# A change to a kernel

A Trainium2 kernel in raw Bass. Each change is traced through the code before it is run; then its result is given, and at the end why.

## The inputs

From the reference program:

~~~python
kernel_name = 'mk_xattn_ffn_d2_seqx_r4_fa2ed1'
~~~

The reference program's inputs, by name, type and shape:

~~~text
x: float32 [4, 1024, 256]
ctx_768: float32 [4, 77, 192]
mask_BxS2_bk0: bool [4, 77]
mask_BxS2_bf1: bool [4, 77]
L0_xattn_ln_x_g: float32 [192]
L0_xattn_ln_x_b: float32 [192]
L0_xattn_ln_l_g: float32 [256]
L0_xattn_ln_l_b: float32 [256]
L0_xattn_qn_g: float32 [64]
L0_xattn_kn_g: float32 [64]
L0_xattn_Wq: float32 [256, 256]
L0_xattn_Wkv: float32 [512, 192]
L0_xattn_Wlkv: float32 [512, 256]
L0_xattn_Wo: float32 [256, 256]
L0_xattn_bo: float32 [256]
L0_ffn_router_w: float32 [8, 256]
L0_ffn_w1: float32 [8, 1024, 256]
L0_ffn_b1: float32 [8, 1024]
L0_ffn_w2: float32 [8, 256, 1024]
L0_ffn_b2: float32 [8, 256]
L1_xattn_Wq: float32 [256, 256]
L1_xattn_Wk: float32 [192, 256]
L1_xattn_Wv: float32 [192, 256]
L1_xattn_Wo: float32 [256, 256]
L1_ffn_gate_w: float32 [256, 8]
L1_ffn_w1: float32 [8, 256, 512]
L1_ffn_w2: float32 [8, 256, 512]
L1_ffn_w3: float32 [8, 512, 256]
~~~

## The kernel

This version passes the check below. Parts that the changes do not touch are left out, as marked.

~~~python
from contextlib import ExitStack
import concourse.bass as bass
from concourse import mybir
F32 = mybir.dt.float32
F16 = mybir.dt.float16
I32 = mybir.dt.int32
U32 = mybir.dt.uint32
U8 = mybir.dt.uint8
ALU = mybir.AluOpType
ACT = mybir.ActivationFunctionType
AX = mybir.AxisListType
P = 128
B = 4
S = 1024
T = B * S // P
TB = S // P
D = 256
DC = 192
M = 77
# ... lines 20 to 22 left out
MASKED = -1e30
# ... lines 24 to 27 left out
E = 8
# ... lines 29 to 32 left out
class Mem:
    def __init__(self, nc, stack):
        self.nc, self.stack, self.own = nc, stack, []
    def sb(self, name, shape, dt=F32):
        return self.stack.enter_context(self.nc.sbuf_tensor(name, shape, dt))
    def ps(self, name, shape, dt=F32):
        return self.stack.enter_context(self.nc.psum_tensor(name, shape, dt))
    def sem(self, name):
        handle = self.nc.alloc_semaphore(name=name)
        self.own.append(handle)
        return handle
# ... lines 44 to 49 left out
def setup(nc, mem, g):
    g.x = mem.sb("x_sb", [P, T, D])
    g.ident = mem.sb("ident", [P, P])
    g.ident16 = mem.sb("ident16", [P, P], F16)
    g.ones = mem.sb("ones", [P, P])
    g.neghalf = mem.sb("neghalf", [P, 64])
    g.ctxT = mem.sb("ctxT", [P, 2, B, MP])
    g.stats = mem.sb("stats", [P, T, 6])
    g.mean = mem.sb("mean", [P, T])
    g.rstd = mem.sb("rstd", [P, T])
    g.gain = mem.sb("gain", [P, HD0])
    g.shift = mem.sb("shift", [P, B + 1])
    g.expert = mem.sb("expert", [1, NT], I32)
    g.slot_token = mem.sb("slot_token", [P, NT * C], U32)
    g.slot_weight = mem.sb("slot_weight", [P, NT * C])
    g.cleared = mem.sem("cleared")
    g.marked = mem.sem("marked")
# ... lines 67 to 81 stand in the diff
        ve = m.sb("ve_c", [M, B])
        rstd = m.sb("rstd_c", [M, B])
# ... lines 84 to 99 left out
        v_step, p_step = m.sem("c_v_step"), m.sem("c_p_step")
        t_done, ev, kv_done, sq_done = m.sem("c_t_done"), m.sem("c_ev"), m.sem("c_kv"), m.sem("c_sq")
        x_step, ld_next = m.sem("c_x"), m.sem("ld_next")
        hi_done, kt_done, kt_ev = m.sem("c_hi"), m.sem("c_ktd"), m.sem("c_ktev")
# ... lines 104 to 153 left out
        def _(pool):
            pool.memset(g.blank[:], 0.0).then_inc(g.marked, 1)
            pool.memset(g.ident[:], 0.0).then_inc(p_step, 1)
            pool.memset(g.ident16[:], 0.0).then_inc(p_step, 1)
            pool.memset(g.ones[:], 1.0).then_inc(g.consts, 1)
            pool.memset(g.neghalf[:], -0.5).then_inc(g.consts, 1)
            pool.wait_ge(p_step, 2)
# ... lines 161 to 163 left out
            pool.wait_ge(g.consts, 4)
            pool.wait_ge(v_step, 9)
# ... lines 166 to 173 stand in the diff
        def _(dve):
            def token_rows(t0, t1):
                if t0 == 0:
                    dve.wait_ge(g.x_in, 16 * B)
                for t in range(t0, t1):
                    dve.bn_stats(g.stats[:, t, :], g.x[:, t, :]).then_inc(x_step, 1)
            dve.wait_ge(ld_ctx, 16)
            for b in range(B):
                dve.bn_stats(stats[:, b, :], ctx[:, b, :]).then_inc(v_step, 1)
            dve.wait_ge(v_step, 4)
            for b in range(B):
                dve.bn_aggr(mv[:, b, :], stats[:, b, :]).then_inc(v_step, 1)
            dve.wait_ge(v_step, 8)
            dve.tensor_scalar(ve[:], mv[:, :, 1], LN_EPS, None, ALU.add).then_inc(v_step, 1)
            dve.wait_ge(p_step, 3)
            for b in range(B):
                dve.tensor_scalar(zc[:, b, :], ctx[:, b, :], mv[:, b, 0:1], rstd[:, b:b + 1],
                                  ALU.subtract, ALU.mult).then_inc(v_step, 1)
            token_rows(0, T // 2)
            dve.wait_ge(sq_done, 1)
            dve.tensor_reduce(ss[:], sq[:].rearrange("p b (h d) -> p (b h) d", d=HD0), AX.X,
                              ALU.add).then_inc(v_step, 1)
            dve.wait_ge(v_step, 14)
# ... lines 197 to 203 stand in the diff
                              kv[:, :, 0:D].rearrange("p b (h d) -> p b h d", d=HD0),
                              rn[:].rearrange("p (b h o) -> p b h o", b=B, o=1).to_broadcast([M, B, H0, HD0]),
                              ALU.mult).then_inc(v_step, 1)
            dve.wait_ge(ld_g, 16 * 7)
            dve.scalar_tensor_tensor(g.gain[:], gq[:], SCALE0, gk[:], ALU.mult, ALU.mult).then_inc(v_step, 1)
            dve.wait_ge(v_step, 17)
            dve.tensor_reduce(gabs[:], g.gain[:], AX.X, ALU.max, apply_absolute_value=True).then_inc(v_step, 1)
            dve.wait_ge(v_step, 18)
            dve.tensor_scalar(g.shift[:, B:B + 1], gabs[:], -float(HD0), None, ALU.mult).then_inc(v_step, 1)
            dve.tensor_scalar(g.shift[0:M, 0:B], mask[:], 1.0, -MASKED, ALU.subtract, ALU.mult).then_inc(v_step, 1)
            dve.wait_ge(v_step, 20)
            dve.tensor_scalar(g.shift[0:M, 0:B], g.shift[0:M, 0:B], g.shift[0:M, B:B + 1], None,
                              ALU.add).then_inc(v_step, 1)
            dve.wait_ge(hi_done, 1)
            dve.tensor_tensor(khl[:, :, 1, :], kn[:], khl[:, :, 0, :], ALU.subtract).then_inc(v_step, 1)
            dve.wait_ge(v_step, 22)
        @block.tensor
        def _(pe):
# ... lines 222 to 238 left out
            pe.wait_ge(hi_done, 1)
            pe.wait_ge(v_step, 22)
            t16 = tr[:].bitcast(F16)
            for n in range(2):
                for h in range(B * H0):
# ... lines 244 to 265 stand in the diff
    STEPS = UNITS * KT
    EACH = TB * B // E
    with ExitStack() as st:
# ... lines 269 to 287 left out
        lo = m.ps("lower_banks", [P, 4, 512])
        mid = m.ps("middle_banks", [P, 2, 512])
        hi = m.ps("upper_banks", [P, 2, 512])
# ... lines 291 to 297 left out
        py = hi[:, 1, :].rearrange("p (c d) -> p c d", c=2)
        def y_bank(i):
            return py if i < 3 else pden.rearrange("p (c d) -> p c d", c=2)
        z_done, t1_done, e1_done, mm_done = m.sem("l_z"), m.sem("l_t1"), m.sem("l_e1"), m.sem("l_mm")
        sq_done, v_ev, ss_done, rn_done, qk_done = m.sem("l_sq"), m.sem("l_v"), m.sem("l_ss"), m.sem("l_rn"), m.sem("l_qk")
        hi_done, lo_done, t3_done, e3_act, e3_dve = m.sem("l_hi"), m.sem("l_lo"), m.sem("l_t3"), m.sem("l_e3a"), m.sem("l_e3v")
# ... lines 304 to 306 left out
        o_done, y_done, x_done, st_done = m.sem("a_o"), m.sem("a_y"), m.sem("a_x"), m.sem("a_st")
# ... lines 308 to 312 left out
        def _(sp):
            sp.wait_ge(g.marked, 1)
            for spare, done in zip(g.spare, w_kept):
# ... lines 316 to 321 stand in the diff
                sp.dma_start(raw[:, j % 2:j % 2 + 1, :].rearrange("p o (k n) -> p (o k) n", k=fetched.shape[1]), fetched
                             ).then_inc(w_ld[j % 2], 16)
# ... lines 324 to 327 left out
            def x_rows(b):
                sp.wait_ge(x_done, UNITS * (b + 1))
                sp.dma_start(g.rows[0][b * S:(b + 1) * S, :].rearrange("(t p) d -> p t d", p=P),
                             g.x[:, b * TB:(b + 1) * TB, :]).then_inc(g.x_home, 16)
            fetch(0)
            fetch(1)
            for j in range(TB * B):
                keep(j)
                if j + 2 < TB * B:
                    fetch(j + 2)
# ... lines 338 to 344 stand in the diff
            return P if k < TB else M
        LAG = 4
        def pipeline(stages):
            for s in range(-1, TB + LAG):
# ... lines 349 to 534 left out
        def sum_up(dve, b, n):
# ... lines 536 to 543 left out
            else:
                dve.wait_ge(acc_done, TB * (UNITS * b + u) + k - 1)
                r = rows(k)
                dve.tensor_tensor(acc[0:r, u % 2], acc[0:r, u % 2], pr[0:r, n % 4], ALU.add).then_inc(acc_done, 1)
        @block.gpsimd
        def _(pool):
            def root(t, i):
                pool.wait_ge(ss_done, 2 * t + 2)
                pool.tensor_tensor(rn[:, i, :], ss[:, i, :], g.neghalf[:, 0:2 * H0], ALU.pow).then_inc(rn_done, 1)
                pool.wait_ge(z_done, t + 1)
                xt = g.x[:, bass.ds(t, 1), :].rearrange("p o d -> p (o d)")
                pool.tensor_tensor(xt, xt, bo[:], ALU.add).then_inc(bo_done, 1)
            with pool.Fori(0, B) as b:
                pool.wait_ge(mm_done, b * TB + 1)
                pool.tensor_copy(cshift[:], g.shift[0:M, bass.ds(b, 1)]).then_inc(vc_done, 1)
                pool.tensor_copy(v[0:M, TB, :], g.vctx[:, bass.ds(b, 1), :].rearrange("p o d -> p (o d)")).then_inc(vc_done, 1)
# ... lines 560 to 565 stand in the diff
                t, i = first + l, l % 2
                if l >= 2:
                    dve.wait_ge(t1_done, t - 1)
                dve.tensor_scalar(z[:, i:i + 1, :], g.x[:, bass.ds(t, 1), :], g.mean[:, bass.ds(t, 1)],
                                  g.rstd[:, bass.ds(t, 1)], ALU.subtract, ALU.mult).then_inc(z_done, 1)
            def sums(first, l):
                t, i = first + l, l % 2
                dve.wait_ge(sq_done, t + 1)
                dve.tensor_reduce(ss[:, i, :], sq[:, i, :].rearrange("p (h d) -> p h d", d=HD0), AX.X,
                                  ALU.add).then_inc(ss_done, 1)
                dve.wait_ge(ss_done, 2 * t + 1)
                dve.tensor_scalar(ss[:, i, :], ss[:, i, :], 1.0 / HD0, RMS_EPS ** 2, ALU.mult, ALU.max).then_inc(ss_done, 1)
# ... lines 578 to 603 left out
            def residual(b, half):
                dve.wait_ge(bo_done, TB * b + TB)
                for r in range(2):
# ... lines 607 to 609 left out
                    dve.tensor_tensor(xt, xt, y_bank(i), ALU.add).then_inc(x_done, 1)
                    dve.wait_ge(x_done, UNITS * b + i + 1)
                    for c in range(2):
                        t = bass.ds(b * TB + 2 * i + c, 1)
                        dve.bn_stats(g.stats[:, t, :], g.x[:, t, :]).then_inc(st_done, 1)
            def weight_low(b, q):
                dve.wait_ge(w_hi, TB * b + q + 1)
                dve.scalar_tensor_tensor(split[:, q % 2, 1, :], raw[:, q % 2, :], WS, split[:, q % 2, 0, :],
                                         ALU.mult, ALU.subtract).then_inc(w_lo, 1)
            def body(b, more):
                first = b * TB
# ... lines 621 to 626 stand in the diff
                    if u > 0 and k == 2:
# ... lines 628 to 632 left out
                if more:
# ... lines 634 to 640 left out
            dve.wait_ge(st_done, T)
# ... lines 642 to 644 left out
C = 2
NT = (2 * B * S + E * (C * P - 1)) // (C * P)
SLOTS = NT * C * P
# ... lines 648 to 653 stand in the diff
    first = 0
    for home in g.homes:
# ... lines 656 to 662 stand in the diff
    SETS = COLS // WAYS
# ... lines 664 to 678 stand in the diff
        ecol = m.sb(nm("ecol"), [P, NT])
        lanes = m.sb(nm("lanes"), [P, P])
        blocks = m.sb(nm("blocks"), [P, NT * C])
# ... lines 682 to 706 stand in the diff
        def _(sp):
            def store(b):
# ... lines 709 to 715 stand in the diff
                if 1 + b < AHEAD:
                    bring_home(sp, g, layer, 1 + b)
            sp.wait_ge(stored, 16 * B)
# ... lines 719 to 728 stand in the diff
                    (rev[:], [[-1, E]], E, 0), (tiles[:], [[1, NT], [0, E]], 0, 0), (lanes[:], [[1, P]], 0, 0),
                    (blocks[:], [[P, NT * C]], 0, 0), (spare[:], [[0, NT], [P, C]], B * S, 1),
                    (ids[:], [[0, 2], [P, T]], -B * S, 1)):
                pool.iota(out, pattern=pattern, base=start, channel_multiplier=by_row,
# ... lines 733 to 739 stand in the diff
                    pe.wait_ge(ev, t - 1)
                for k in range(2):
# ... lines 742 to 750 stand in the diff
            for t in range(1, T):
# ... lines 752 to 762 stand in the diff
                    pe.wait_ge(lane_dve if n % 2 else lane_act, n // 2 + 1)
                    pe.wait_ge(block_done, 2 * n + 2)
                pe.matmul(pinv[:, 0:2 * NT * C], lane_hot[n % 2][:, w, :], block_hot[n % 2][:, w].rearrange("p h n -> p (h n)"),
                          start=(c == 0), stop=(c == COLS - 1)).then_inc(inv_done, 1)
        @block.scalar
        def _(act):
            def copy_out(t):
                act.wait_ge(t_done, t + 1)
                if t >= 2:
                    act.wait_ge(lg_done, t - 1)
                act.copy(zTs[:, t % 2], pz[t % 2][:, 0:2, :]).then_inc(ev, 1)
            def token_high(t):
# ... lines 775 to 788 stand in the diff
                for w in range(WAYS):
                    c = n * WAYS + w
                    last = act.activation(apart[:, w, :], lanes[:], ACT.Abs,
                                          bias=lane[:].rearrange("p k t -> p (k t)")[:, c:c + 1])
                last.then_inc(apart_done, 1)
                act.wait_ge(apart_done, n // 2 + 1)
# ... lines 795 to 802 stand in the diff
        def _(dve):
            def center(t):
                if t >= R:
                    dve.wait_ge(t_done, t - R + 1)
                dve.tensor_scalar(z[:, t % R, :], g.x[:, t, :], g.mean[:, t:t + 1], g.rstd[:, t:t + 1],
                                  ALU.subtract, ALU.mult).then_inc(z_done, 1)
            def token_low(t):
# ... lines 810 to 886 stand in the diff
            def per_lane(x, width):
                return x[:].rearrange("p (o n) -> p o n", o=1).to_broadcast([P, WAYS, width])
            def same_block(n):
                if n >= 2:
                    dve.wait_ge(inv_done, WAYS * (n - 1))
                dve.tensor_tensor(block_hot[n % 2][:, :, 0, :], per_lane(blocks, NT * C), per_column(block_of, n, NT * C),
                                  ALU.is_equal).then_inc(same_done, 1)
                if n % 2:
                    dve.tensor_tensor(lane_hot[1][:], per_lane(lanes, P), per_column(place, n, P), ALU.is_equal
# ... lines 896 to 909 stand in the diff
            step(dve.tensor_copy(g.expert[:], ecol[0:1, :]))
# ... lines 911 to 919 stand in the diff
    NU = 8
# ... lines 921 to 924 left out
    SPLIT = 1 + KINDS * E // 2
    with ExitStack() as st:
        m = Mem(nc, st)
        nm = g.name
        zt = m.sb(nm("zt"), [P, 2, C, 2 * D], F16)
        zTs = m.sb(nm("zTt"), [P, 2, 4, C * P], F16)
        h32 = m.sb(nm("h32"), [P, 2, 2, C * P])
        gt = m.sb(nm("g32"), [P, 2, 2, C * P]) if layer else None
# ... lines 933 to 940 left out
        py = [m.ps(nm(f"pyt{i}"), [P, 2, D]) for i in range(C)]
        ld = [m.sem(nm(f"zld{i}")) for i in range(2)]
# ... lines 943 to 953 left out
        hi_done, lo_done, dn_done, yev = m.sem(nm("hid")), m.sem(nm("lod")), m.sem(nm("dn")), m.sem(nm("yev"))
# ... lines 955 to 1073 left out
        def steps(eng, body):
# ... lines 1075 to 1091 left out
        def _(act):
            if layer == 0:
                act.wait_ge(w_kept[0], 16)
            def body(i, s, early):
# ... lines 1096 to 1111 left out
                def high(q):
# ... lines 1113 to 1118 left out
                    src = gt if layer else h32
# ... lines 1120 to 1127 left out
        def _(dve):
# ... lines 1129 to 1133 left out
            def hidden(i, s, early):
# ... lines 1135 to 1146 left out
                src = gt if layer else h32
# ... lines 1148 to 1151 left out
            def result(i, s, half, early):
# ... lines 1153 to 1158 left out
                for c in range(C):
                    share = g.slot_weight[:, bass.ds(C * i + c, 1)]
# ... lines 1161 to 1200 left out
def attention1_context(nc, g, a, at):
    with ExitStack() as st:
        m = Mem(nc, st)
        wk = m.sb("wk1", [P, 2, D])
# ... lines 1205 to 1213 left out
        ld, pool_done, mm_done, v_step, v_ev = m.sem("k_ld"), m.sem("k_pool"), m.sem("k_mm"), m.sem("k_v"), m.sem("k_vev")
# ... lines 1215 to 1256 left out
        def _(dve):
# ... lines 1258 to 1262 left out
            for hg in range(2):
                dve.scalar_tensor_tensor(kT[:, hg].rearrange("p b m -> p (b m)"), pk[:, hg, 0:B * M], SCALE1,
                                         mask[:].rearrange("p b m -> p (b m)"), ALU.mult, ALU.mult).then_inc(v_step, 1)
            dve.wait_ge(v_step, 4)
            dve.wait_ge(pool_done, 3)
            dve.tensor_reduce(odd[:], own[:].rearrange("p (r o) -> p o r", o=2), AX.X, ALU.add).then_inc(v_step, 1)
            dve.wait_ge(v_step, 5)
            for b in range(B):
                for hg in range(2):
                    dve.tensor_tensor(at.k[:, b, hg], kT[:, hg, b:b + 1, :].to_broadcast([P, 2, M]),
                                      odd[:].rearrange("p (o n) -> p o n", n=1).to_broadcast([P, 2, M]),
                                      ALU.mult).then_inc(kbd_done, 1)
            dve.wait_ge(kbd_done, 2 * B)
def attention1(nc, g, at):
    R = 4
# ... lines 1278 to 1283 stand in the diff
        zT = m.sb("zT1", [P, 2, P])
        qT = m.sb("qT1", [P, 2, P])
        s = m.sb("s1", [P, SLOT, H1, M])
        mx = m.sb("mx1", [P, SLOT, H1])
        sm = m.sb("sm1", [P, SLOT, H1])
# ... lines 1289 to 1293 left out
        stats = m.sb("stats1", [P, R, 6])
        mv = m.sb("mv1", [P, R, 2])
        ve = m.sb("ve1", [P, R])
        rstd = m.sb("rstd1", [P, R])
        psc = m.ps("psc1", [P, C, 512])
# ... lines 1299 to 1301 left out
        z_done, t_done, zT_ev, q_done, q_ev = (m.sem("b_" + n) for n in ("z", "t", "zTev", "q", "qev"))
        s_done, add_done, max_done, sub_done, e_done = (m.sem("b_" + n) for n in ("s", "add", "max", "sub", "e"))
        sum_done, r_done, n_done = (m.sem("b_" + n) for n in ("sum", "r", "n"))
        pt_done, pt_ev, v_done, o_done, o_ev, y_done, x_done, st_done = (
            m.sem("b_" + n) for n in ("pt", "ptev", "v", "o", "oev", "y", "x", "st"))
        seen, agg_done, ve_done, root_done = (m.sem("b_" + n) for n in ("seen", "agg", "ve", "root"))
        k_done = m.sem("b_k")
        ld = [m.sem(f"b_ld{i}") for i in range(2)]
        recycle(nc, g, m)
        block = st.enter_context(nc.Block())
        def steps(eng, body):
# ... lines 1313 to 1318 left out
            for c in range(head, 2 * TB + LAG + 2):
                body((B - 2) * TB, B - 2, c, lambda x: x < 2 * TB)
        @block.sync
        def _(sp):
            src = g.rows[0][0:B * S, :].rearrange("(t p) d -> p t d", p=P)
            for r in range(2):
                sp.dma_start(g.x[:, r:r + 1, :], src[:, r:r + 1, :]).then_inc(ld[r], 16)
            with sp.Fori(1, T // 2) as n:
                for r in range(2):
                    sp.wait_ge(ld[r], 16 * n)
                    sp.dma_start(g.x[:, bass.ds(2 * n + r, 1), :], src[:, bass.ds(2 * n + r, 1), :]).then_inc(ld[r], 16)
            for r in range(2):
                sp.wait_ge(ld[r], 16 * (T // 2))
            for b in range(B):
                sp.wait_ge(x_done, TB * (b + 1))
                sp.dma_start(g.rows[1][b * S:(b + 1) * S, :].rearrange("(t p) d -> p t d", p=P),
                             g.x[:, b * TB:(b + 1) * TB, :]).then_inc(g.x_home, 16)
        @block.tensor
        def _(pe):
            def body(base, b0, c, live):
                if live(c):
# ... lines 1340 to 1342 left out
                    pe.wait_ge(z_done, t + 1)
# ... lines 1344 to 1346 left out
                d = c - LAG
# ... lines 1348 to 1399 left out
        def _(act):
            def body(base, b0, c, live):
# ... lines 1402 to 1426 left out
                if live(c - 2):
                    i, t = (c - 2) % SLOT, base + c - 2
                    act.wait_ge(sub_done, t + 1)
                    act.activation(s[:, i], s[:, i], ACT.Exp).then_inc(e_done, 1)
            steps(act, body)
        def per_key(x):
            return x.rearrange("p (h o) -> p h o", o=1).to_broadcast([P, H1, M])
# ... lines 1434 to 1439 stand in the diff
                    pool.tensor_tensor(rstd[:, i:i + 1], ve[:, i:i + 1], g.neghalf[:, 0:1], ALU.pow).then_inc(root_done, 1)
                d = c - LAG
                if live(c - 3):
                    i = (c - 3) % SLOT
                    pool.wait_ge(r_done, base + c - 2)
                    pool.tensor_tensor(s[:, i], s[:, i], per_key(rs[:, i, :]), ALU.mult).then_inc(n_done, 1)
                if live(c - 1):
                    i = (c - 1) % SLOT
                    pool.wait_ge(max_done, base + c)
                    pool.tensor_tensor(s[:, i], s[:, i], per_key(mx[:, i, :]), ALU.subtract).then_inc(sub_done, 1)
            steps(pool, body)
        @block.vector
        def _(dve):
            def center(base, c):
# ... lines 1454 to 1456 left out
                i = c % R
                dve.wait_ge(root_done, t + 1)
                dve.tensor_scalar(z[:, c % 2:c % 2 + 1, :], g.x[:, bass.ds(t, 1), :], mv[:, i, 0:1],
                                  rstd[:, i:i + 1], ALU.subtract, ALU.mult).then_inc(z_done, 1)
            def variance(base, c):
                i = c % R
                dve.bn_aggr(mv[:, i, :], stats[:, i, :]).then_inc(agg_done, 1)
            def with_eps(base, c):
                t, i = base + c, c % R
                dve.wait_ge(agg_done, t + 1)
                dve.tensor_scalar(ve[:, i:i + 1], mv[:, i, 1:2], LN_EPS, None, ALU.add).then_inc(ve_done, 1)
            def tile_stats(base, b0, c):
                t = base + c
                dve.wait_ge(ld[c % 2], 16 * (TB // 2) * b0 + 16 * (c // 2) + 16)
# ... lines 1471 to 1476 stand in the diff
                        dve.wait_ge(pt_done, 4 * (t - SLOT) + 4)
                    dve.wait_ge(s_done, t + 1)
                    dve.tensor_tensor(s[:, i].rearrange("p (n j) m -> p n j m", n=C),
                                      psc[:, :, 0:4 * M].rearrange("p n (j m) -> p n j m", m=M),
                                      at.bias[:, bass.ds(b0 + (c - 1) // TB, 1), :].rearrange("p (n o) m -> p n o m", n=1)
                                      .to_broadcast([P, C, 4, M]), ALU.add).then_inc(add_done, 1)
                d = c - LAG - 1
                if live(d):
# ... lines 1485 to 1487 left out
                    dve.tensor_tensor(xt, xt, back[:, 0:D].rearrange("p (o d) -> p o d", o=1), ALU.add).then_inc(x_done, 1)
                    dve.wait_ge(x_done, t + 1)
                    dve.bn_stats(g.stats[:, bass.ds(t, 1), :], xt).then_inc(st_done, 1)
# ... lines 1491 to 1536 left out
def program(nc, a, out):
# ... lines 1538 to 1542 left out
    g.rows = [nc.dram_tensor("token_rows", [B * S + SPARE, D], F32, kind="Internal").ap(), out]
# ... lines 1544 to 1551 left out
    with ExitStack() as whole:
        mem = Mem(nc, whole)
        setup(nc, mem, g)
        with ExitStack() as st:
# ... lines 1556 to 1560 left out
            g.gl = m.sb("gl", [P, 2])
            g.bl = m.sb("bl", [P, 2])
# ... lines 1563 to 1576 stand in the diff
        with ExitStack() as st:
            m = Mem(nc, st)
# ... lines 1579 to 1585 left out
            attention1(nc, g, at)
        g.phase = "e1_"
# ... lines 1588 to 1594 stand in the diff
def kernel(**inputs):
# ... lines 1596 to 1604 left out
~~~

## The check

Each version is built for the chip and then run in the instruction-level simulator with its race detector on. The run must end, and the outputs must be finite and agree with the reference within bounds. A version can fail by a data race, a semaphore race, a deadlock, NaN or inf, wrong values, a read of memory that it has not written, or a refusal by the build. The simulator fills memory that was never written with NaN and refuses most reads of bytes that still belong to an earlier tile.

## Change 1, to the kernel above

~~~diff
--- before.py
+++ after.py
@@ -67,15 +67,15 @@
     g.x_in = mem.sem("x_in")
     g.consts = mem.sem("consts")
     g.stat_steps, g.stat_roots = mem.sem("stat_steps"), mem.sem("stat_roots")
-    g.stat_seen, g.stat_runs = 0, 1
+    g.stat_tmp = mem.sb("stat_tmp", [P, 4, T])
+    g.stat_ve = mem.sb("stat_ve", [P, T])
+    g.gw = mem.sb("gate_rows", [P, 2, 2, E])
     g.x_home = mem.sem("x_home")
     g.w_home = [mem.sem(f"w_home{i}") for i in range(2)]
 def attention0_inputs(nc, g, a):
     with ExitStack() as st:
         m = Mem(nc, st)
         ctx = m.sb("ctx", [M, B, DC])
-        tmp = m.sb("tok_tmp", [P, 4, T])
-        tok_ve = m.sb("tok_ve", [P, T])
         zc = m.sb("zc", [M, B, DC])
         stats = m.sb("stats_c", [M, B, 6])
         mv = m.sb("mv_c", [M, B, 2])
@@ -166,8 +166,7 @@
             pool.tensor_tensor(rstd[:], ve[:], g.neghalf[0:M, 0:B], ALU.pow).then_inc(p_step, 1)
             pool.wait_ge(v_step, 15)
             pool.tensor_tensor(rn[:], ss[:], g.neghalf[0:M, 0:B * H0], ALU.pow).then_inc(p_step, 1)
-            pool.wait_ge(g.stat_steps, 7)
-            pool.tensor_tensor(g.rstd[:], tok_ve[:], g.neghalf[:, 0:T], ALU.pow).then_inc(g.stat_roots, 1)
+            roots(pool, g, 1, 0, T)
             pool.wait_ge(g.stat_roots, 1)
             pool.wait_ge(p_step, 4)
         @block.vector
@@ -197,7 +196,7 @@
             dve.tensor_scalar(ss[:], ss[:], 1.0 / HD0, RMS_EPS ** 2, ALU.mult, ALU.max).then_inc(v_step, 1)
             token_rows(T // 2, T)
             dve.wait_ge(x_step, T)
-            summarise(dve, g, tmp, tok_ve, True)
+            summarise(dve, g, 1, 0, T, True)
             dve.wait_ge(p_step, 4)
             dve.wait_ge(sq_done, 2)
             dve.tensor_tensor(kn[:].rearrange("p (b h) d -> p b h d", b=B),
@@ -244,22 +243,25 @@
                     last = pe.transpose(t16[:, 2 * n + h // 8, (h % 8) * MP:(h % 8) * MP + M],
                                         khl[:, h, n:n + 2, :].rearrange("p o d -> p (o d)"), g.ident16[0:M, 0:M])
             last.then_inc(kt_done, 1)
-def summarise(dve, g, tmp, ve, twice):
-    seen = g.stat_seen
-    g.stat_seen += 7
-    stats, steps = g.stats, g.stat_steps
+def summarise(dve, g, run, t0, t1, twice):
+    seen = 7 * (run - 1)
+    tmp, ve = g.stat_tmp[:, :, t0:t1], g.stat_ve[:, t0:t1]
+    stats, steps = g.stats[:, t0:t1, :], g.stat_steps
     dve.tensor_tensor(tmp[:, 0, :], stats[:, :, 1], stats[:, :, 4], ALU.add).then_inc(steps, 1)
     dve.tensor_tensor(tmp[:, 1, :], stats[:, :, 1], stats[:, :, 4], ALU.subtract).then_inc(steps, 1)
     dve.tensor_tensor(tmp[:, 2, :], stats[:, :, 2], stats[:, :, 5], ALU.add).then_inc(steps, 1)
     dve.wait_ge(steps, seen + 3)
-    dve.tensor_scalar(g.mean[:], tmp[:, 0, :], 0.5, None, ALU.mult).then_inc(steps, 1)
+    dve.tensor_scalar(g.mean[:, t0:t1], tmp[:, 0, :], 0.5, None, ALU.mult).then_inc(steps, 1)
     dve.tensor_tensor(tmp[:, 3, :], tmp[:, 1, :], tmp[:, 1, :], ALU.mult).then_inc(steps, 1)
     dve.wait_ge(steps, seen + 5)
     dve.scalar_tensor_tensor(tmp[:, 0, :], tmp[:, 3, :], D / 4, tmp[:, 2, :], ALU.mult, ALU.add).then_inc(steps, 1)
     dve.wait_ge(steps, seen + 6)
     grow, eps = (1.0 + LN_EPS, LN_EPS ** 2) if twice else (1.0, LN_EPS)
-    dve.tensor_scalar(ve[:], tmp[:, 0, :], grow / D, eps, ALU.mult, ALU.add).then_inc(steps, 1)
-def attention0(nc, g):
+    dve.tensor_scalar(ve, tmp[:, 0, :], grow / D, eps, ALU.mult, ALU.add).then_inc(steps, 1)
+def roots(pool, g, run, t0, t1):
+    pool.wait_ge(g.stat_steps, 7 * run)
+    pool.tensor_tensor(g.rstd[:, t0:t1], g.stat_ve[:, t0:t1], g.neghalf[:, t0:t1], ALU.pow).then_inc(g.stat_roots, 1)
+def attention0(nc, g, a):
     HALF = S // 2
     KT = TB + 1
     UNITS = 4
@@ -316,6 +318,8 @@
                 sp.dma_start(spare.rearrange("(c p) d -> p c d", p=P), g.blank[:]).then_inc(done, 16)
             sp.dma_start(g.zrows[B * S:B * S + SPARE, :].rearrange("(c p) d -> p c d", p=P), g.blank[:].bitcast(F16)
                          ).then_inc(g.cleared, 16)
+            for i, gate in enumerate((a["routerT"], a["gate"])):
+                sp.dma_start(g.gw[:, i], gate.rearrange("(k p) e -> p k e", p=P)).then_inc(g.cleared, 16)
             def fetch(j):
                 src, first = g.pieces[0][j % EACH]
                 fetched = src(j // EACH)
@@ -338,7 +342,7 @@
                 if j >= TB and j % TB == 1:
                     x_rows(j // TB - 1)
             x_rows(B - 1)
-            sp.wait_ge(g.cleared, 16)
+            sp.wait_ge(g.cleared, 48)
             for i in range(2):
                 sp.wait_ge(w_kept[i], 16 * (TB * B // 2 + 1))
         def rows(k):
@@ -560,6 +564,7 @@
                 with pool.Fori(0, TB // 2) as n:
                     for i in range(2):
                         root(b * TB + 2 * n + i, i)
+            roots(pool, g, 2, 0, LAST)
         @block.vector
         def _(dve):
             def center(first, l):
@@ -621,6 +626,9 @@
                 pipeline([(lambda l: center(first, l), -1, 2), (lambda l: low(first, l), 3, 0),
                           (lambda l: norm(first, l), 2, 0), (lambda l: sums(first, l), 1, 0),
                           (lambda l: queries_out(first, l), 4, 0), (lambda l: l % 2 and weight_low(b, l // 2), 4, 0)])
+                if not more:
+                    dve.wait_ge(st_done, LAST)
+                    summarise(dve, g, 2, 0, LAST, False)
                 for n in range(STEPS):
                     u, k = divmod(n, KT)
                     sum_up(dve, b, n)
@@ -648,6 +656,8 @@
 PIECE = 1024
 SPARE = C * P
 AHEAD = 5
+AFTER = 2
+LAST = (B - 1) * TB
 def bring_home(eng, g, layer, e):
     if e > 0:
         eng.wait_ge(g.w_home[layer], 32 * e)
@@ -656,7 +666,7 @@
         n = home.shape[3]
         eng.dma_start(home[:, :, e, :], g.parts[layer][:, :, e, first:first + n]).then_inc(g.w_home[layer], 16)
         first += n
-def route(nc, g, layer, gate):
+def route(nc, g, layer):
     R = 4
     COLS = 2 * T
     WAYS = 8
@@ -664,15 +674,13 @@
     with ExitStack() as st:
         m = Mem(nc, st)
         nm = g.name
-        stat_tmp = m.sb(nm("stat_tmp"), [P, 4, T])
-        stat_ve = m.sb(nm("stat_ve"), [P, T])
         z = m.sb(nm("z"), [P, R, D])
         parts = g.x[:].bitcast(F16)
         lane_hot = [m.sb(nm(f"lane_hot{i}"), [P, WAYS, P]) for i in range(2)]
         block_hot = [m.sb(nm(f"block_hot{i}"), [P, WAYS, 2, NT * C]) for i in range(2)]
         apart = m.sb(nm("apart"), [P, WAYS, P])
         zTs = m.sb(nm("zTs"), [P, 2, 2, P])
-        gw = m.sb(nm("gw"), [P, 2, E])
+        gw = g.gw[:, layer]
         upper = m.sb(nm("upper"), [P, P])
         rev = m.sb(nm("rev"), [P, E])
         tiles = m.sb(nm("tiles"), [P, NT, E])
@@ -682,25 +690,26 @@
         spare = m.sb(nm("spare"), [P, NT * C])
         ids = m.sb(nm("ids"), [P, 2, T])
         lg, l2, oh0 = (m.sb(nm(f"r{i}"), [P, T, E]) for i in range(3))
-        oh1, wk, wk2, ex = (z[:, i, :].rearrange("p (t e) -> p t e", e=E) for i in range(4))
+        oh1, wk, wk2, ex = (lane_hot[0][:, 2 * i:2 * i + 2, :].rearrange("p w (t e) -> p (w t) e", e=E) for i in range(4))
         m0, m1, r0, e1, sm, den = (m.sb(nm(f"c{i}"), [P, T]) for i in range(6))
         slot, lane, place, block_of, low8, token, share = (m.sb(nm(f"s{i}"), [P, 2, T]) for i in range(7))
         sloti, lanei, low8i = (m.sb(nm(f"si{i}"), [P, 2, T], I32) for i in range(3))
         cnt, cumt, base = (m.sb(nm(f"e{i}"), [P, E]) for i in range(3))
+        passed = m.sb(nm("passed"), [P, T + 1, E])
         cnti, cntj = (m.sb(nm(f"ei{i}"), [P, E], I32) for i in range(2))
         pz = [m.ps(nm(f"pz{i}"), [P, 4, P]) for i in range(2)]
-        plg = m.ps(nm("plg"), [P, 512])
+        plg = [m.ps(nm(f"plg{i}"), [P, 512]) for i in range(2)]
         prk = m.ps(nm("prk"), [P, 512])
         ptot = m.ps(nm("ptot"), [P, 512])
         pinv = m.ps(nm("pinv"), [P, 512])
-        ld, z_done, hi_done, lo_done = m.sem(nm("ld")), m.sem(nm("z_")), m.sem(nm("hi")), m.sem(nm("lo"))
+        z_done, hi_done, lo_done = m.sem(nm("z_")), m.sem(nm("hi")), m.sem(nm("lo"))
+        chosen, shifted, lanes_known = (m.sem(nm(n)) for n in ("chosen", "shifted", "lanes_known"))
+        scanned = m.sem(nm("scanned"))
         t_done, ev, lg_done, p_step = m.sem(nm("t")), m.sem(nm("ev")), m.sem(nm("lg")), m.sem(nm("p"))
         v_step, ex_done, rk_done = m.sem(nm("v")), m.sem(nm("ex")), m.sem(nm("rk"))
         stored = m.sem(nm("stored"))
         apart_done, lane_act, lane_dve, same_done, block_done, inv_done = (
             m.sem(nm(n)) for n in ("apart", "lane_a", "lane_v", "same", "blk", "inv"))
-        summed, roots = g.stat_seen + 7, g.stat_runs
-        g.stat_runs += 2
         recycle(nc, g, m)
         block = st.enter_context(nc.Block())
         @block.sync
@@ -709,7 +718,6 @@
                 sp.wait_ge(lo_done, TB * (b + 1))
                 sp.dma_start(g.zrows[b * S:(b + 1) * S, :].rearrange("(t p) d -> p t d", p=P),
                              parts[:, b * TB:(b + 1) * TB, :]).then_inc(stored, 16)
-            sp.dma_start(gw[:], gate.rearrange("(k p) e -> p k e", p=P)).then_inc(ld, 16)
             bring_home(sp, g, layer, 0)
             for b in range(B):
                 store(b)
@@ -719,10 +727,8 @@
             sp.wait_ge(g.x_home, 16 * B * (layer + 1))
         @block.gpsimd
         def _(pool):
-            pool.wait_ge(g.stat_steps, summed)
-            for t0, t1 in ((0, 4), (4, T)):
-                pool.tensor_tensor(g.rstd[:, t0:t1], stat_ve[:, t0:t1], g.neghalf[:, t0:t1], ALU.pow
-                                   ).then_inc(g.stat_roots, 1)
+            roots(pool, g, 3 + 2 * layer, LAST, T)
+            pool.memset(passed[:, 0, :], 0.0).then_inc(p_step, 1)
             pool.affine_select(out=upper[:], in_=g.ones[:], compare_op=ALU.is_gt, fill=0.0, base=0,
                                pattern=[[1, P]], channel_multiplier=-1).then_inc(p_step, 1)
             for out, pattern, start, by_row in (
@@ -733,7 +739,6 @@
                           allow_small_or_imprecise_dtypes=True).then_inc(p_step, 1)
         @block.tensor
         def _(pe):
-            pe.wait_ge(ld, 16)
             def turn(t):
                 pe.wait_ge(z_done, t + 1)
                 if t >= 2:
@@ -742,9 +747,12 @@
                     last = pe.transpose(pz[t % 2][:, k, :], z[:, t % R, k * P:(k + 1) * P], g.ident[:])
                 last.then_inc(t_done, 1)
             def logits(t):
+                b, r = divmod(t, TB)
                 pe.wait_ge(ev, t + 1)
+                if b >= 2 and r == 0:
+                    pe.wait_ge(chosen, b - 1)
                 for k in range(2):
-                    last = pe.matmul(plg[:, t * E:(t + 1) * E], zTs[:, t % 2, k, :], gw[:, k, :],
+                    last = pe.matmul(plg[b % 2][:, r * E:(r + 1) * E], zTs[:, t % 2, k, :], gw[:, k, :],
                                      start=(k == 0), stop=(k == 1))
                 last.then_inc(lg_done, 1)
             turn(0)
@@ -752,11 +760,12 @@
                 turn(t)
                 logits(t - 1)
             logits(T - 1)
-            pe.wait_ge(p_step, 7)
-            pe.wait_ge(v_step, CHOSEN)
-            sel = z[:, 1, :]
-            pe.matmul(prk[:, 0:T * E], upper[:], sel, start=True, stop=True)
-            pe.matmul(ptot[:, 0:T * E], g.ones[:], sel, start=True, stop=True).then_inc(rk_done, 1)
+            pe.wait_ge(p_step, 8)
+            pe.wait_ge(chosen, B)
+            pe.matmul(prk[:, 0:T * E], upper[:], lane_hot[0][:, 2:4, :].rearrange("p w n -> p (w n)"), start=True, stop=False)
+            pe.wait_ge(scanned, E)
+            pe.matmul(prk[:, 0:T * E], g.ones[:], passed[:, 0:T, :].rearrange("p t e -> p (t e)"), start=False, stop=True)
+            pe.matmul(ptot[:, 0:E], g.ones[:], passed[:, T, :], start=True, stop=True).then_inc(rk_done, 1)
             for c in range(COLS):
                 n, w = divmod(c, WAYS)
                 if w == 0:
@@ -775,14 +784,19 @@
                 if t % TB == 0:
                     act.wait_ge(g.x_home, 16 * (B * layer + t // TB + 1))
                 act.copy(parts[:, t, 0:D], z[:, t % R, :]).then_inc(hi_done, 1)
+            def exponentials(b):
+                ts = slice(b * TB, (b + 1) * TB)
+                act.wait_ge(shifted, b + 1)
+                act.activation(ex[:, ts, :], l2[:, ts, :], ACT.Exp).then_inc(ex_done, 1)
+                act.activation(e1[:, ts], sm[:, ts], ACT.Exp).then_inc(ex_done, 1)
             for t in range(T):
                 copy_out(t)
                 token_high(t)
-            act.wait_ge(v_step, SHIFTED)
-            act.activation(ex, l2[:], ACT.Exp).then_inc(ex_done, 1)
-            act.activation(e1[:], sm[:], ACT.Exp).then_inc(ex_done, 1)
-            act.wait_ge(p_step, 7)
-            act.wait_ge(v_step, LANES)
+                if t >= TB and t % TB == AFTER + 2:
+                    exponentials(t // TB - 1)
+            exponentials(B - 1)
+            act.wait_ge(p_step, 8)
+            act.wait_ge(lanes_known, 1)
             for n in range(0, SETS, 2):
                 if n:
                     act.wait_ge(lane_act, n // 2)
@@ -795,8 +809,8 @@
                 if n:
                     act.wait_ge(inv_done, WAYS * (n - 1))
                 act.activation(lane_hot[0][:], apart[:], ACT.Relu, bias=g.ones[:, 0:1], scale=-1.0).then_inc(lane_act, 1)
-        def over_e(x):
-            return x.rearrange("p (t o) -> p t o", o=1).to_broadcast([P, T, E])
+        def over_e(x, n=T):
+            return x.rearrange("p (t o) -> p t o", o=1).to_broadcast([P, n, E])
         def over_t(x, n=T, p=P):
             return x.rearrange("p (o e) -> p o e", o=1).to_broadcast([p, n, E])
         @block.vector
@@ -810,77 +824,80 @@
                 dve.wait_ge(hi_done, t + 1)
                 dve.tensor_tensor(parts[:, t, D:2 * D], z[:, t % R, :], parts[:, t, 0:D], ALU.subtract
                                   ).then_inc(lo_done, 1)
-            summarise(dve, g, stat_tmp, stat_ve, False)
-            dve.wait_ge(g.stat_roots, roots + 1)
+            n = [0]
+            def step(ins):
+                n[0] += 1
+                ins.then_inc(v_step, 1)
+                dve.wait_ge(v_step, n[0])
+            def choose(b):
+                ts = slice(b * TB, (b + 1) * TB)
+                dve.wait_ge(lg_done, (b + 1) * TB)
+                step(dve.tensor_copy(lg[:, ts, :].rearrange("p t e -> p (t e)"), plg[b % 2][:, 0:TB * E]))
+                for src, top, oh in ((lg, m0, oh0), (l2, m1, oh1)):
+                    step(dve.tensor_reduce(top[:, ts], src[:, ts, :], AX.X, ALU.max))
+                    step(dve.tensor_tensor(wk[:, ts, :], src[:, ts, :], over_e(top[:, ts], TB), ALU.is_equal))
+                    step(dve.tensor_tensor(wk2[:, ts, :], wk[:, ts, :], over_t(rev[:], TB), ALU.mult))
+                    step(dve.tensor_reduce(r0[:, ts], wk2[:, ts, :], AX.X, ALU.max))
+                    step(dve.tensor_tensor(oh[:, ts, :], over_t(rev[:], TB), over_e(r0[:, ts], TB), ALU.is_equal))
+                    if src is lg:
+                        step(dve.scalar_tensor_tensor(l2[:, ts, :], oh0[:, ts, :], MASKED, lg[:, ts, :],
+                                                      ALU.mult, ALU.add))
+                dve.tensor_tensor(wk[:, ts, :], oh0[:, ts, :], oh1[:, ts, :], ALU.add).then_inc(chosen, 1)
+                if b == B - 1:
+                    dve.wait_ge(chosen, B)
+                    for e in range(E):
+                        dve.tensor_tensor_scan(passed[:, 1:T + 1, e], g.ones[:, 0:T], wk[:, :, e], 0.0,
+                                               ALU.mult, ALU.add).then_inc(scanned, 1)
+                step(dve.tensor_tensor(l2[:, ts, :], lg[:, ts, :], over_e(m0[:, ts], TB), ALU.subtract))
+                dve.tensor_tensor(sm[:, ts], m1[:, ts], m0[:, ts], ALU.subtract).then_inc(shifted, 1)
+            def weigh(b):
+                ts = slice(b * TB, (b + 1) * TB)
+                dve.wait_ge(ex_done, 2 * b + 2)
+                step(dve.tensor_reduce(den[:, ts], ex[:, ts, :], AX.X, ALU.add))
+                step(dve.tensor_scalar(den[:, ts], den[:, ts], 1e-9, 1.0, ALU.mult, ALU.add))
+                step(dve.tensor_tensor(den[:, ts], den[:, ts], e1[:, ts], ALU.add))
+                step(dve.reciprocal(share[:, 0, ts], den[:, ts]))
+                step(dve.tensor_tensor(share[:, 1, ts], share[:, 0, ts], e1[:, ts], ALU.mult))
+            dve.wait_ge(g.stat_roots, 2 + 2 * layer)
             for t in range(R):
-                if t == 1:
-                    dve.wait_ge(g.stat_roots, roots + 2)
                 center(t)
             for t in range(T):
                 token_low(t)
                 if t + R < T:
                     dve.wait_ge(lo_done, t + 1)
+                    if t + R == LAST:
+                        dve.wait_ge(g.stat_roots, 3 + 2 * layer)
                     center(t + R)
-            n = [0]
-            def step(ins):
-                n[0] += 1
-                ins.then_inc(v_step, 1)
-                dve.wait_ge(v_step, n[0])
-            dve.wait_ge(lg_done, T)
-            dve.wait_ge(lo_done, T)
-            dve.wait_ge(p_step, 7)
-            step(dve.tensor_copy(lg[:].rearrange("p t e -> p (t e)"), plg[:, 0:T * E]))
-            for src, top, oh in ((lg, m0, oh0), (l2, m1, oh1)):
-                step(dve.tensor_reduce(top[:], src[:], AX.X, ALU.max))
-                step(dve.tensor_tensor(wk, src[:], over_e(top[:]), ALU.is_equal))
-                step(dve.tensor_tensor(wk2, wk, over_t(rev[:]), ALU.mult))
-                step(dve.tensor_reduce(r0[:], wk2, AX.X, ALU.max))
-                step(dve.tensor_tensor(oh[:], over_t(rev[:]), over_e(r0[:]), ALU.is_equal))
-                if src is lg:
-                    step(dve.scalar_tensor_tensor(l2[:].rearrange("p t e -> p (t e)"), oh0[:].rearrange("p t e -> p (t e)"),
-                                                  MASKED, lg[:].rearrange("p t e -> p (t e)"), ALU.mult, ALU.add))
-            step(dve.tensor_tensor(wk, oh0[:], oh1, ALU.add))
-            assert n[0] == CHOSEN
-            step(dve.tensor_tensor(l2[:], lg[:], over_e(m0[:]), ALU.subtract))
-            step(dve.tensor_tensor(sm[:], m1[:], m0[:], ALU.subtract))
-            assert n[0] == SHIFTED, n[0]
+                if t == 1:
+                    summarise(dve, g, 3 + 2 * layer, LAST, T, False)
+                if t == 2:
+                    dve.wait_ge(p_step, 8)
+                if t >= TB and t % TB == AFTER:
+                    choose(t // TB - 1)
+                if t >= TB and t % TB == AFTER + 3:
+                    weigh(t // TB - 1)
+            choose(B - 1)
             dve.wait_ge(rk_done, 1)
-            dve.wait_ge(ex_done, 1)
-            step(dve.tensor_reduce(den[:], ex, AX.X, ALU.add))
-            tot = ptot[:, 0:T * E].rearrange("p (t e) -> p t e", e=E)
-            step(dve.tensor_copy(ex, tot))
-            step(dve.tensor_scalar(wk2, ex, 0.0, 1.0, ALU.mult, ALU.add))
-            for e in range(E):
-                last = dve.tensor_tensor_scan(l2[:, :, e], wk2[:, :, e], ex[:, :, e], 0.0, ALU.mult, ALU.add)
-                n[0] += 1
-                last.then_inc(v_step, 1)
-            dve.wait_ge(v_step, n[0])
-            step(dve.tensor_scalar(cnti[:], l2[:, T - 1, :], float(C * P - 1), None, ALU.add))
+            step(dve.tensor_scalar(cnti[:], ptot[:, 0:E], float(C * P - 1), None, ALU.add))
             step(dve.tensor_scalar(cntj[:], cnti[:], (C * P).bit_length() - 1, None, ALU.logical_shift_right))
             step(dve.tensor_copy(cnt[:], cntj[:]))
-            step(dve.tensor_tensor_scan(cumt[:], wk2[:, 0, :], cnt[:], 0.0, ALU.mult, ALU.add))
+            step(dve.tensor_tensor_scan(cumt[:], g.ones[:, 0:E], cnt[:], 0.0, ALU.mult, ALU.add))
             step(dve.tensor_tensor(base[:], cumt[:], cnt[:], ALU.subtract))
             step(dve.tensor_scalar(base[:], base[:], float(C * P), None, ALU.mult))
-            step(dve.tensor_tensor(l2[:], l2[:], ex, ALU.subtract))
-            step(dve.tensor_tensor(l2[:], l2[:], prk[:, 0:T * E].rearrange("p (t e) -> p t e", e=E), ALU.add))
-            step(dve.tensor_tensor(l2[:], l2[:], over_t(base[:]), ALU.add))
+            step(dve.tensor_tensor(l2[:], prk[:, 0:T * E].rearrange("p (t e) -> p t e", e=E), over_t(base[:]), ALU.add))
             for k, oh in enumerate((oh0, oh1)):
                 step(dve.tensor_tensor(wk2, oh[:], l2[:], ALU.mult))
                 step(dve.tensor_reduce(slot[:, k, :], wk2, AX.X, ALU.add))
             step(dve.tensor_copy(sloti[:], slot[:]))
             step(dve.tensor_scalar(lanei[:], sloti[:], P - 1, None, ALU.bitwise_and))
-            step(dve.tensor_scalar(lane[:], lanei[:], -1.0, None, ALU.mult))
-            assert n[0] == LANES, n[0]
+            dve.tensor_scalar(lane[:], lanei[:], -1.0, None, ALU.mult).then_inc(lanes_known, 1)
+            dve.wait_ge(lanes_known, 1)
             step(dve.tensor_tensor(block_of[:], slot[:], lane[:], ALU.add))
             step(dve.tensor_copy(place[:], lanei[:]))
             step(dve.tensor_scalar(low8i[:], sloti[:], C * P - 1, None, ALU.bitwise_and))
             step(dve.tensor_scalar(low8[:], low8i[:], -1.0, None, ALU.mult))
             step(dve.tensor_tensor(token[:], ids[:], low8[:], ALU.add))
-            dve.wait_ge(ex_done, 2)
-            step(dve.tensor_scalar(den[:], den[:], 1e-9, 1.0, ALU.mult, ALU.add))
-            step(dve.tensor_tensor(den[:], den[:], e1[:], ALU.add))
-            step(dve.reciprocal(share[:, 0, :], den[:]))
-            step(dve.tensor_tensor(share[:, 1, :], share[:, 0, :], e1[:], ALU.mult))
+            weigh(B - 1)
             def per_column(x, n, width):
                 return x[:].rearrange("p k t -> p (k t)")[:, n * WAYS:(n + 1) * WAYS].rearrange(
                     "p (w o) -> p w o", o=1).to_broadcast([P, WAYS, width])
@@ -896,14 +913,14 @@
                                       ).then_inc(lane_dve, 1)
             same_block(0)
             for i in range(SETS):
-                if i + 1 < SETS:
-                    same_block(i + 1)
                 hot = block_hot[i % 2]
                 dve.wait_ge(same_done, i + 1)
                 dve.tensor_tensor(hot[:, :, 1, :], hot[:, :, 0, :], per_column(share, i, NT * C), ALU.mult
                                   ).then_inc(block_done, 1)
                 dve.tensor_tensor(hot[:, :, 0, :], hot[:, :, 0, :], per_column(token, i, NT * C), ALU.mult
                                   ).then_inc(block_done, 1)
+                if i + 1 < SETS:
+                    same_block(i + 1)
             step(dve.tensor_tensor(tiles[:], tiles[:], over_t(cumt[:], NT), ALU.is_ge))
             step(dve.tensor_reduce(ecol[:], tiles[:], AX.X, ALU.add))
             step(dve.tensor_scalar(ecol[:], ecol[:], float(E - 1), None, ALU.min))
@@ -911,9 +928,6 @@
             dve.wait_ge(inv_done, COLS)
             step(dve.tensor_tensor(g.slot_token[:], pinv[:, 0:NT * C], spare[:], ALU.add))
             step(dve.tensor_copy(g.slot_weight[:], pinv[:, NT * C:2 * NT * C]))
-CHOSEN = 13
-SHIFTED = 15
-LANES = 42
 def experts(nc, g, a, layer):
     F = F0 if layer == 0 else F1
     NF = F // P
@@ -1278,6 +1292,7 @@
     LAG = 4
     SLOT = 4
     C = 4
+    SUMMARY = TB + LAG + 3
     with ExitStack() as st:
         m = Mem(nc, st)
         z = m.sb("z1", [P, 2, D])
@@ -1434,6 +1449,8 @@
         @block.gpsimd
         def _(pool):
             def body(base, b0, c, live):
+                if c == SUMMARY:
+                    roots(pool, g, 4, 0, LAST)
                 if live(c + 1):
                     i = (c + 1) % R
                     pool.wait_ge(ve_done, base + c + 2)
@@ -1471,6 +1488,9 @@
                 dve.wait_ge(g.consts, 4)
                 dve.bn_stats(stats[:, c % R, :], g.x[:, bass.ds(t, 1), :]).then_inc(seen, 1)
             def body(base, b0, c, live):
+                if c == SUMMARY:
+                    dve.wait_ge(st_done, LAST)
+                    summarise(dve, g, 4, 0, LAST, False)
                 if live(c - 1):
                     i, t = (c - 1) % SLOT, base + c - 1
                     if c - 1 >= SLOT:
@@ -1563,14 +1583,14 @@
             g.bo = m.sb("bo_row", [P, D])
             g.wo = m.sb("wo0", [P, 2, D])
             attention0_inputs(nc, g, a)
-            attention0(nc, g)
+            attention0(nc, g, a)
         wA = mem.sb("weights_a", [P, 2, E, 2 * F0], F16)
         def block_of(w, part, e, offset, n):
             return w[:, part, bass.ds(e, 1), offset:offset + n].rearrange("p o n -> p (o n)")
         with ExitStack() as st:
             wB = Mem(nc, st).sb("weights_b", [P, 2, E, (F0 // P) * D], F16)
             g.homes = [wA, wB]
-            route(nc, g, 0, a["routerT"])
+            route(nc, g, 0)
             g.up_w = lambda part, e, k, f: block_of(wA, part, e, k * F0 + f * P, P)
             g.down_w = lambda part, e, f: block_of(wB, part, e, f * D, D)
             experts(nc, g, a, 0)
@@ -1588,7 +1608,7 @@
         with ExitStack() as st:
             w3 = Mem(nc, st).sb("weights_3", [P, 2, E, (F1 // P) * D], F16)
             g.homes = [wA, w3]
-            route(nc, g, 1, a["gate"])
+            route(nc, g, 1)
             g.up_w = lambda part, e, k, f: block_of(wA, part, e, f // 4 * PIECE + k * F1 + f % 4 * P, P)
             g.down_w = lambda part, e, f: block_of(w3, part, e, f * D, D)
             experts(nc, g, a, 1)
~~~

### Trace

1. Hunks in order.
 - `setup`: `g.stat_tmp` [P,4,32], `g.stat_ve`, `g.gw` [P,2,2,E] become persistent; the `stat_seen`/`stat_runs` counters go.
 - `attention0_inputs`: local temporaries removed; `summarise(..., 1, 0, T, True)` and `roots(pool, g, 1, 0, T)`.
 - `summarise` takes a run and a token range; `roots` is new.
 - `attention0`: two gate DMAs on `g.cleared` (wait 16 becomes 48); run 2 over tokens 0:24 on DVE and Pool.
 - `route`: run 3 or 5 over 24:32; `plg` becomes two banks; `oh1, wk, wk2, ex` move from `z` to `lane_hot[0]`; `passed` is new; semaphores `chosen`, `shifted`, `lanes_known`, `scanned` are new; `ld` goes; selection is done per batch in `choose`, `exponentials`, `weigh`; the prefix over tiles moves into `prk`; `same_block(i + 1)` is issued later.
 - `attention1`: run 4 at `c == SUMMARY` (8+4+3 = 15).
 - `program`: call signatures.

2. Run numbers. `seen = 7 * (run - 1)` gives 0, 7, 14, 21, 28 for runs 1 to 5, and `roots` waits 7, 14, 21, 28, 35. `g.stat_roots` reaches 1 to 5, and `route` waits 2 and 3, then 4 and 5. The counts agree.

3. Does run 2 overwrite `g.mean` or `g.rstd` that `center` still reads? Run 2 touches 0:24, while the batch 3 centers read 24:32. The Pool `root` loop has already waited `z_done` up to 32 before `roots(pool, g, 2, 0, LAST)`, so every center has finished. `st_done` rises by 8 per batch, so 24 means batches 0 to 2; the exact place of the second `residual` call is in omitted lines.

4. Gate rows. `g.cleared` receives 16 + 16 + 16, and only the full 48 is waited for in the printed code. That closes `gw` before `route` starts. `g.gw[:, layer]` selects routerT for 0 and gate for 1, as the old arguments did.

5. PSUM in `route`: `pz` 2, `plg` 2, `prk`, `ptot`, `pinv` make 7 banks of 8. `logits(16)` writes `plg[0]` again after `chosen >= 1`, which follows the copy of `plg[0]` by `choose(0)` (a `step` that waits for its completion). The banks alternate properly.

6. Can the interleaved loops stall? `choose(0)` runs at DVE t = 10 and needs `lg_done` 8; PE needs `z_done` 9 for that, and `center(8)` was issued at t = 4. `exponentials(0)` is at ACT t = 12, needs `shifted` 1, which `choose(0)` gives. `weigh(0)` at DVE t = 13 needs `ex_done` 2, and ACT reaches it after `copy_out(12)`, whose center was issued at DVE t = 8. Last trip: `choose(3)` follows the loop and needs `lg_done` 32; PE then waits `p_step` 8, `chosen` 4 and `scanned` 8. `p_step` counts memset 1, affine_select 1, six iotas: 8. No cycle appears.

7. The new sums. `passed[:, 0]` is zero, and the scan with ones writes rows 1 to 32. `prk` opens with `start=True, stop=False`, and the ones product adds `passed[:, 0:T]`, so it holds the rank plus earlier tiles; `ptot[:, 0:E]` holds totals. The formula matches the old one.

8. `l2` is read by ACT in `exponentials(3)`: `act.activation(ex[:, ts, :], l2[:, ts, :], ACT.Exp)` with ts = 24:32, released by `shifted >= 4`. Which line keeps DVE from overwriting it? After `choose(B - 1)` DVE waits only `rk_done`, then reaches `step(dve.tensor_tensor(l2[:], prk..., over_t(base[:]), ALU.add))`, which writes all 32 tiles. `rk_done` comes from PE, which waits `p_step`, `chosen` and `scanned`; `chosen` 4 is even incremented before `shifted` 4. No edge runs from the ACT read to the DVE write. The removed code had `dve.wait_ge(ex_done, 1)` before any rewrite of `l2`; now the wait for `ex_done` 8 stands in `weigh(B - 1)`, far below. This is an unordered write after read on `l2[:, 24:32, :]`. On a usual schedule ACT finishes in time, since several DVE steps intervene, but nothing orders it.

9. The alias `ex`. `lane_hot[0][:, 2 * i:2 * i + 2, :]` with i = 3 is ways 6 and 7; tokens 24:32 of `ex` are way 7, columns 64 to 127. DVE increments `lanes_known` with the write of `lane`, then issues `block_of`, `place`, `low8i`, `low8`, `token`, and only then `weigh(3)`, whose first step reads `ex[:, 24:32, :]`. ACT, after `act.wait_ge(lanes_known, 1)`, runs trip n = 0: eight Abs into `apart`, its own `apart_done` wait, then `act.activation(lane_hot[0][:], apart[:], ACT.Relu, ...)`. The `inv_done` wait stands under `if n:` and is skipped. Does anything order the DVE read before this write? `lanes_known` precedes the read in DVE's program, and `ex_done` 8 runs from ACT's earlier Exp to DVE, the other direction. Nothing does. Overlap would put one-hot values into the sum `den` of batch 3. Formerly `ex` lay in `z[:, 3]`, which no later ACT write touched.

10. Remaining aliases in `lane_hot[0]`. `wk` is read by PE before `rk_done`, and `oh1` and `wk2` are used up by steps that complete before `lanes_known`; those three are ordered before the Relu. The `same_block` move has `block_hot` guarded by `inv_done` and `same_done`.

11. Attention 1: DVE waits `st_done` 24 at c = 15 of the final traced part, whose base is 16; the residual index there is c − 5 = 10, so tiles to at least 25 were issued before it. That is reachable.

12. Weighing: two pairs between ACT and DVE lack any edge on every schedule, `l2` (met first) and `ex` against the Relu into `lane_hot[0]`. The engines are independent and ordered only by semaphores, as the Trainium skill states in its architecture overview. A detector that judges by ordering reports the pair even where timing is kind. No earlier stall, build refusal or unwritten read was found. The forecast is a data race in `route` for layer 0.

Verdict before the run: it fails with a data race (chance of passing: 4 in 100).

### Result

The version failed with a data race.

~~~text
RaceCondition: Single-core race (core 0)
WRITE(e0_r1) without proper synchronization with prior op READ(e0_r1) which is Activation instruction #459, but this WRITE is only synchronized with Activation instructions through #458.
Prior Instruction I-3877 : ACT Activation wait:S[e0_shifted]>=4 out=[dt.float32@e0_lane_hot0_set+960:[[1024, 128], [1, 64]]] in=[dt.float32@e0_r1_set+192:[[256, 128], [1, 64]], 0, 1, 0] func=ActivationFunctionType.Exp  update:S[e0_ex]++1
Current Instruction I-4265 : DVE TensorTensor wait:S[e0_v]>=73 out=[dt.float32@e0_r1_set:[[256, 128], [1, 256]]] in=[dt.float32@e0_prk_set:[[512, 128], [1, 256]], dt.float32@e0_e2_set:[[8, 128], [0, 32], [1, 8]]] op=AluOpType.add  update:S[e0_v]++1
~~~

## Trying a fix

Step 8's fault: I-3877, the batch 3 Exp after `shifted` 4, reads `l2`; I-4265, behind `v` 73, rewrites it. Moving `weigh(B - 1)` above both supplies the missing `ex_done` 8 and finishes reading `ex` before `lanes_known`, which also cures step 9.

~~~diff
--- before.py
+++ after.py
@@ -879,4 +879,5 @@
             choose(B - 1)
             dve.wait_ge(rk_done, 1)
+            weigh(B - 1)
             step(dve.tensor_scalar(cnti[:], ptot[:, 0:E], float(C * P - 1), None, ALU.add))
             step(dve.tensor_scalar(cntj[:], cnti[:], (C * P).bit_length() - 1, None, ALU.logical_shift_right))
@@ -898,5 +899,4 @@
             step(dve.tensor_scalar(low8[:], low8i[:], -1.0, None, ALU.mult))
             step(dve.tensor_tensor(token[:], ids[:], low8[:], ALU.add))
-            weigh(B - 1)
             def per_column(x, n, width):
                 return x[:].rearrange("p k t -> p (k t)")[:, n * WAYS:(n + 1) * WAYS].rearrange(
~~~

The wait for `ex_done` 8 now precedes the `l2` rewrite, and the reduction of `ex` completes before `lanes_known` releases the Relu. `exponentials(B - 1)` needs only `shifted` 4, already issued by `choose(B - 1)`, so no cycle arises. `step` counts for itself, and no memory is added. The remaining risk is a later fault, in the experts, attention 1 or layer 1, that the first stop hid. Chance of passing: 87 in 100.

The patched version failed with a semaphore race.

~~~text
SemaphoreRace: Activation (I-12646) waits for semaphore $106 x_home >= 80, which can be met by SP (I-9176) (incremented it to 80) and also by SP (I-9182) (incremented it to 128): on hardware the wait may pass after either.
~~~

### A second try, on top of the first

The data race is gone; the layer 1 fault it hid now shows. There `token_high(0)` waits for `x_home` 80: 64 from layer 0 plus the first store of `attention1`, I-9176. The fourth, I-9182, brings 128. SP separates these stores only by `x_done`, so I-9182 follows neither I-9176's completion nor ACT's wait. Formerly PE began `route` with `pe.wait_ge(ld, 16)` on a gate load that SP issued after all four stores. Its completion likely covered theirs, and ACT reached its wait through PE's transposes. Removing `ld` removed that order; the loads of `attention0` come too early to replace it. Each store must follow the previous completion. Waiting in SP keeps ACT's waits per batch and the gate rows preloaded. No other printed place needs it.

~~~diff
--- before.py
+++ after.py
@@ -1347,4 +1347,5 @@
             for b in range(B):
                 sp.wait_ge(x_done, TB * (b + 1))
+                sp.wait_ge(g.x_home, 16 * (B + b))
                 sp.dma_start(g.rows[1][b * S:(b + 1) * S, :].rearrange("(t p) d -> p t d", p=P),
                              g.x[:, b * TB:(b + 1) * TB, :]).then_inc(g.x_home, 16)
~~~

SP now waits for 64, 80, 96 and 112 before the four stores, so each later increment is ordered after those that ACT's waits for 80, 96 and 112 count; 128 is the last. The 64 is already there from layer 0, and a store completes without help from compute, so no cycle arises. What remains is another order that the gate load gave unseen, or a later fault in layer 1. Chance of passing: 85 in 100.

The patched version passed the check.

The run confirms both edits together; the patched version was not run on a chip. The patch cures the faults. It gives up overlaps, among them batch 3's weighing with ACT's first `Abs` and `Relu`, and the stores of `attention1` with each other. "No other printed place needs it" is a guess: `x_rows` in `attention0` has no printed `x_home` wait, and its order rests partly on left-out lines. The cure for `ex` was not tested alone. "Each store must follow the previous completion" is too strict: a semaphore of its own for each store would also keep the counts apart.

## Why change 1 failed

The first rule is that engines are ordered only through semaphores, from the architecture page. The `Exp` and the rewrite of `l2` were ordered by the removed `dve.wait_ge(ex_done, 1)`. On a chip the hazard is real by that page, though six DVE steps stand between the `rk_done` wait and the write; the damage is not run.

The second fault has its own rule: for a wait for at least a count, an increment that it did not count is safe if ordered after the wait, or after the increments that the wait counted. It races only if ordered after neither.

The Trainium skill's page on DMA gives the ground: a DMA raises its semaphore engine by engine, so two in flight on one semaphore can mix their counts. ACT could then write `parts`, which is `g.x`, while a store still reads it. Before the change the gate load came later on SP's queue, and by that page its increments land after the earlier writes of the same engines. That damage is not run either.

The trace in hindsight. The forecast was right about the first failure, and step 8 decided it. The message's `e0_lane_hot0_set+960` also confirms step 9's layout: 7 × 128 + 64 is way 7, column 64.

Step 9's fault follows from the printed lines, but neither failing run reported it. The patched version does not have it, because `weigh(B - 1)` completes before `lanes_known`.

The trace missed the fault in layer 1. Step 1 lists that `ld` goes and step 4 checks that the gate rows arrive, but neither asks what else the wait on that load had ordered.

Steps 3 and 11 rest partly on left-out lines, the position of the second `residual` call and the body of `steps`. Step 8's remark that ACT usually finishes in time is a guess, not run.

To carry over. When whole-tensor work is split into batches and a consumer's wait moves later, list each buffer the other engine still reads and find the wait that precedes its next overwrite, aliased scratch included. When a load and its wait move away, ask also which earlier transfers that wait had ordered.
